# A change to a kernel

A Trainium2 kernel in raw Bass. Each change is traced through the code before it is run; then its result is given, and at the end why.

## The kernel

This version passes the check below. Parts that the changes do not touch are left out, as marked.

~~~python
from contextlib import ExitStack
import concourse.bass as bass
from concourse import mybir
F32 = mybir.dt.float32
F32R = mybir.dt.float32r
ALU = mybir.AluOpType
ACT = mybir.ActivationFunctionType
AX_X = mybir.AxisListType.X
P = 128
PATCH = 32
CH = 4
D1 = CH * PATCH * PATCH
HID = 192
EPS = 1e-5
EMBED = (96, 144, 192)
RATIO = (2, 3, 4)
FF = 768
def vit_block(nc, x, ln1_g, ln1_b, W_proj, b_proj, ln2_g, ln2_b, Wq, Wk, Wv, lambda_p, Wo, bo,
              w_fc, b_fc, w_out, b_out, alpha_e, alpha_r, out):
    B, _, IMG, _ = x.shape
    SIDE = IMG // PATCH
    NTOK = SIDE * SIDE
    BH = 32
    HALVES = B // BH
    TILES = HALVES * SIDE
    TT = SIDE * BH
    HEADS = lambda_p.shape[0]
    DH = HID // HEADS
    HQ = P // BH
    HPG = HEADS // HQ
    GW = HPG * DH
    G5 = 5
    KC = 8
    SLOTS = 4
    NK = D1 // P
    WC = 8
    NC = NK // KC
    NWC = NK // WC
    YW = 2 * HID + 2
    LO = HID + 2
    KH = HID // 2
    SSQ = 400
    MT = FF // P
    HT = SIDE * TT
    SCALE = float(DH) ** -0.5
# ... lines 46 to 52 stand in the diff
            return ctx.enter_context(nc.sbuf_tensor(name, shape, dt))
        def sem(name):
            return ctx.enter_context(nc.semaphore(name))
        xn = sb("xn", [P, 2, PATCH * IMG])
        xT = sb("xT", [P, SLOTS, KC * TT])
        xh = sb("xh", [P, SLOTS, KC, XW], F32R)
        xl = sb("xl", [P, SLOTS, KC, XW], F32R)
        wraw = sb("wraw", [P, NK, HID])
        whl = sb("whl", [P, NK, YW], F32R)
        squares = sb("squares", [P, PATCH * PATCH])
        oT = squares[:, 0:2 * NTOK * BH].rearrange("p (k n b) -> p k n b", k=2, n=NTOK)
        ssq = sb("ssq", [P, TILES * SIDE])
        rows = sb("rows", [NK, 2, P])
        rows2 = sb("rows2", [NK, 2, P])
        gb = sb("gb", [P, 2, NK])
        ident = sb("ident", [P, P])
        sel = sb("sel", [P, BH])
        ones = sb("ones", [P, TT])
        colsum = sb("colsum", [TT, HID])
        bias1 = sb("bias1", [TT, HID])
        bc = sb("bc", [TT, 5, HID])
        st = sb("st", [TT, 32])
# ... lines 75 to 88 stand in the diff
        oc = sb("oc", [P, NTOK, GW])
        hT2 = sb("hT2", [KH, 2, HT])
        w0T = sb("w0T", [KH, 2, FF])
        w1T = sb("w1T", [P, MT, HID])
        brow = sb("brow", [MT, P])
        b0 = sb("b0", [P, MT])
        al = sb("al", [P, 6])
        msk = sb("msk", [P, 3, 3, MT])
        cf = sb("cf", [P, 3, MT])
        cb = sb("cb", [P, 3])
        flat = wraw[:, :, :].rearrange("p a b -> p (a b)")
# ... lines 100 to 105 stand in the diff
        ps = ctx.enter_context(nc.psum_tensor("ps", [P, 8, 512], F32))
# ... lines 107 to 116 stand in the diff
        small_in = sem("small_in")
        at_in = [sem(f"at_in{i}") for i in range(HALVES)]
        out_done = sem("out_done")
        zeroed, ident_ok, sel_ok, ones_ok, msk_ok = (sem("zeroed"), sem("ident_ok"), sem("sel_ok"),
                                                     sem("ones_ok"), sem("msk_ok"))
        rows_ok = sem("rows_ok")
        rowsT_ok, gb_ok, betaW_ok = sem("rowsT_ok"), sem("gb_ok"), sem("betaW_ok")
        wg_ok, wh_ok, wl_ok = sem("wg_ok"), sem("wh_ok"), sem("wl_ok")
        xT_ok, xh_ok, xl_ok, sq_ok = sem("xT_ok"), sem("xh_ok"), sem("xl_ok"), sem("sq_ok")
        chunk_done, y_ok, y_read = sem("chunk_done"), sem("y_ok"), sem("y_read")
        var_ok, std_ok = sem("var_ok"), sem("std_ok")
        hn_ok, tr_ok, hT_ok, qkv_ps_ok, qkv_ok = (sem("hn_ok"), sem("tr_ok"), sem("hT_ok"),
                                                  sem("qkv_ps_ok"), sem("qkv_ok"))
        sc_ok, exp_ok, oc_ok, oT_ps_ok, oT_ok = (sem("sc_ok"), sem("exp_ok"), sem("oc_ok"),
                                                 sem("oT_ps_ok"), sem("oT_ok"))
        wo_ps_ok, h1_ok = sem("wo_ps_ok"), sem("h1_ok")
        hn2_ok, tr2_ok, hT2_ok = sem("hn2_ok"), sem("tr2_ok"), sem("hT2_ok")
        fc_ok, gelu_ok, pj_ok, res_ok = sem("fc_ok"), sem("gelu_ok"), sem("pj_ok"), sem("res_ok")
        prep_ps, prep_sb, wsc_ok, w1_ok, b0_ok = (sem("prep_ps"), sem("prep_sb"), sem("wsc_ok"),
                                                  sem("w1_ok"), sem("b0_ok"))
        lam_ok, cf_ok, fb_ok, bo_ok, fbadd_ok = (sem("lam_ok"), sem("cf_ok"), sem("fb_ok"),
                                                 sem("bo_ok"), sem("fbadd_ok"))
        wlp_ok, x1s_ok, cs_ok, csb_ok, zero_ok = (sem("wlp_ok"), sem("x1s_ok"), sem("cs_ok"), sem("csb_ok"),
                                                  sem("zero_ok"))
        pprod_ok, pprod_used, mix_ok, heads_out = sem("pprod_ok"), sem("pprod_used"), sem("mix_ok"), sem("heads_out")
        dve_step, act_step, pool_step = sem("dve_step"), sem("act_step"), sem("pool_step")
        heads_dram = nc.dram_tensor("heads_dram", (HALVES, HQ, BH, NTOK, G5 * GW), F32, kind="Internal").ap()
# ... lines 144 to 150 left out
        def load_w(eng, k, cs):
            wv = W_proj.rearrange("(p q c) n -> c q p n", q=PATCH, c=CH)
            for c in cs:
                eng.dma_start(wraw[c * PATCH:(c + 1) * PATCH, k * WC:(k + 1) * WC, :],
                              wv[c, :, k * WC:(k + 1) * WC, :]).then_inc(w_in[k], 16)
        def qk(half, m, n0, nn, m0, mm):
            a, shape = at[half], [P, nn, mm, GW]
            return (a[:, n0:n0 + nn, m * GW:(m + 1) * GW].unsqueeze(2).to_broadcast(shape),
                    a[:, m0:m0 + mm, (2 + m) * GW:(3 + m) * GW].unsqueeze(1).to_broadcast(shape))
        def pv(half, i):
            shape = [P, SIDE, NTOK * HPG, DH]
            return (pr[:, 0, :].rearrange("p (n a) -> p n a", n=NTOK)[:, SIDE * i:SIDE * (i + 1)].unsqueeze(3)
                    .to_broadcast(shape),
                    vc[:, :, :].rearrange("p m (h d) -> p (m h) d", d=DH).unsqueeze(1).to_broadcast(shape))
        @block.sync
        def _(sp):
# ... lines 167 to 170 left out
            for k in range(1, NWC):
# ... lines 172 to 175 left out
            for kt in range(2):
                for w, a, n in ((Wq, 0, 2 * HID), (Wk, 2 * HID, 2 * HID), (Wv, 4 * HID, HID)):
                    sp.dma_start(wqkv[:, kt, a:a + n], w[kt * KH:(kt + 1) * KH, :]).then_inc(wqkv_in, 16)
            sp.wait_ge(zero_ok, 1)
# ... lines 180 to 182 left out
            sp.dma_start(al[:, 0:3], alpha_e.partition_broadcast(P)).then_inc(small_in, 16)
            sp.dma_start(al[:, 3:6], alpha_r.partition_broadcast(P)).then_inc(small_in, 16)
            for g in range(HQ):
                sp.dma_start(lam[g * BH:(g + 1) * BH, 0, :],
                             lambda_p[g * HPG:(g + 1) * HPG, 0, 0].partition_broadcast(BH)).then_inc(small_in, 16)
            sp.dma_start(brow[:, :], b_fc.rearrange("(t p) -> t p", p=P)).then_inc(small_in, 16)
            def send_heads(t):
                half, n0 = t // SIDE, (t % SIDE) * SIDE
                sp.wait_ge(qkv_ok, t + 1)
                for w in range(SIDE):
                    sp.dma_start(heads_dram[half, :, :, n0 + w, :].rearrange("g b e -> b g e"),
# ... lines 194 to 196 left out
                sp.dma_start(at[half][:, n0:n0 + SIDE, :],
                             heads_dram[half, :, :, n0:n0 + SIDE, :].rearrange("g b n e -> (g b) n e"))\
                    .then_inc(at_in[half], 16)
            for t in range(TILES):
                if t + 2 < TILES:
# ... lines 202 to 204 left out
                if t + 2 == TILES:
# ... lines 206 to 211 left out
            send_heads(TILES - 1)
            for t in range(TILES):
                sp.wait_ge(res_ok, t + 1)
                half, hrow = t // SIDE, t % SIDE
                for w in range(SIDE):
                    sp.dma_start(out[half * BH:(half + 1) * BH, hrow * SIDE + w, :],
                                 h0[w * BH:(w + 1) * BH, t, :]).then_inc(out_done, 16)
            sp.wait_ge(out_done, 16 * SIDE * TILES)
        @block.gpsimd
        def _(pool):
            pool.memset(ident[:, :], 0.0).then_inc(zeroed, 1)
            pool.wait_ge(zeroed, 1)
            pool.affine_select(out=ident[:, :], in_=ident[:, :], compare_op=ALU.not_equal, fill=1.0, base=0,
                               pattern=[[-1, P]], channel_multiplier=1).then_inc(ident_ok, 1)
            pool.memset(msk[:, :, :, :], 1.0).then_inc(zeroed, 1)
            pool.wait_ge(zeroed, 2)
            for i, e in enumerate(EMBED):
# ... lines 229 to 239 stand in the diff
                    pool.tensor_tensor(xl[:, kc, :, 0:TT], xT[:, kc, :].rearrange("p (k t) -> p k t", t=TT),
                                       xh[:, kc, :, 0:TT].bitcast(F32), ALU.subtract).then_inc(xl_ok, 1)
            items = [0]
            def item(out, in0, in1):
                i = items[0]
                items[0] += 1
                if i >= 2:
                    pool.wait_ge(pprod_used, i - 1)
                pool.tensor_tensor(out(pprod[i % 2]), in0, in1, ALU.mult).then_inc(pprod_ok, 1)
            def scores(t):
                half = t // SIDE
                pool.wait_ge(at_in[half], 16 * (t % SIDE + 1))
                for n0, nn, m0, mm in PIECES[t % SIDE]:
                    item(lambda b: b[:, 0:nn * mm * GW].rearrange("p (n m e) -> p n m e", n=nn, m=mm),
                         *qk(half, 1, n0, nn, m0, mm))
# ... lines 255 to 271 stand in the diff
            for k, e1 in enumerate(EMBED):
                v = wfc[:, :, e0:e1]
                pool.tensor_tensor(v, v, cf[:, k, :].unsqueeze(2).to_broadcast([P, MT, e1 - e0]),
                                   ALU.mult).then_inc(wsc_ok, 1)
                e0 = e1
            def residual_bo(t):
                pool.wait_ge(hn_ok, t + 1)
                pool.tensor_tensor(h0[:, t, :], h0[:, t, :], bc[:, 3, :], ALU.add).then_inc(bo_ok, 1)
            def residual_fb(t):
                pool.wait_ge(fb_ok, 3)
                pool.wait_ge(hn2_ok, t + 1)
# ... lines 283 to 290 stand in the diff
            scores(5)
            pool.wait_ge(prep_sb, 7)
            e0 = 0
            for k, e1 in enumerate(EMBED):
                v = w1T[:, :, e0:e1]
                pool.tensor_tensor(v, v, cf[:, k, :].unsqueeze(2).to_broadcast([P, MT, e1 - e0]),
                                   ALU.mult).then_inc(w1_ok, 1)
                e0 = e1
            for t in range(SIDE):
                residual_fb(t)
            values(1)
            for t in range(SIDE, TILES):
                residual_fb(t)
# ... lines 304 to 313 stand in the diff
                if c >= SLOTS:
                    act.wait_ge(chunk_done, c - SLOTS + 1)
                act.activation(xh[:, kc, :, 0:TT], xT[:, kc, :].rearrange("p (k t) -> p k t", t=TT),
                               ACT.Copy).then_inc(xh_ok, 1)
            def square(t):
                act.wait_ge(x_in[t % 2], 64 * (t // 2 + 1))
# ... lines 320 to 325 left out
            def hT_copy(t):
                act.wait_ge(tr_ok, t + 1)
                act.activation(hT[:, :, :].rearrange("p k t -> p (k t)"), TR[0:KH, 0:2 * TT],
                               ACT.Copy).then_inc(hT_ok, 1)
            def qkv_copy(t):
                act.wait_ge(qkv_ps_ok, t + 1)
                if t:
                    act.wait_ge(heads_out, 16 * SIDE * t)
# ... lines 334 to 353 stand in the diff
            split_high(0, 1)
            high_w(2)
            split_high(0, 2)
            high_w(3)
            split_high(0, 3)
            square(0)
# ... lines 360 to 364 left out
            for t in range(TILES):
                for _ in range(3):
                    sqrt_()
                if t >= 1:
                    qkv_copy(t - 1)
                if t + 2 < TILES:
                    split_high(t + 2, 0)
                    split_high(t + 2, 1)
                hT_copy(t)
                if t + 2 < TILES:
                    split_high(t + 2, 2)
# ... lines 376 to 381 stand in the diff
                act.wait_ge(prep_ps, i + 1)
                src = PREP[i % 4]
                if i < 4:
                    a, n = (0, 4 * P) if i % 2 == 0 else (4 * P, 2 * P)
                    act.activation(w0T[:, i // 2, a:a + n], src[0:KH, 0:n], ACT.Copy).then_inc(prep_sb, 1)
                elif i < 7:
                    a = 2 * (i - 4)
                    act.activation(w1T[:, a:a + 2, :].rearrange("p t e -> p (t e)"), src[:, 0:2 * HID],
# ... lines 390 to 397 stand in the diff
                    src = OTB[i][0:GW, 0:SIDE * P].rearrange("p (n k g b) -> p g k n b", k=2, g=2, b=BH)
# ... lines 399 to 423 stand in the diff
            def step(ins):
                n[0] += 1
# ... lines 426 to 435 stand in the diff
                    c = NC * t + kc
                    if c >= SLOTS:
                        dve.wait_ge(xl_ok, c - SLOTS + 1)
                    w = KC * TT
# ... lines 440 to 447 stand in the diff
                dve.wait_ge(y_ok, t + 1)
                if t == 0:
# ... lines 450 to 477 stand in the diff
            def sum_items(out, view):
                used[0] += 1
                dve.wait_ge(pprod_ok, used[0])
                dve.tensor_reduce(out, view(pprod[(used[0] - 1) % 2]), AX_X, ALU.add).then_inc(pprod_used, 1)
                dve.wait_ge(pprod_used, used[0])
# ... lines 483 to 495 stand in the diff
                                           q, k, ALU.mult))
                    step(dve.tensor_reduce(out(0), view(prod), AX_X, ALU.add))
                    sum_items(out(1), view)
# ... lines 499 to 505 stand in the diff
            def softmax_mix(half):
                e = by_row(pr[:, :, :])
                dve.wait_ge(exp_ok, half + 1)
                step(dve.tensor_reduce(mx[:, :, :], e.rearrange("p a m h -> p a h m"), AX_X, ALU.add))
                step(dve.reciprocal(mx[:, :, :], mx[:, :, :]))
                dve.wait_ge(lam_ok, 1)
                r1 = mx[:, NTOK:2 * NTOK, :]
                step(dve.tensor_tensor(r1, r1, lam[:, 1, :].unsqueeze(1).to_broadcast([P, NTOK, HPG]), ALU.mult))
                step(dve.tensor_tensor(e, e, mx[:, :, :].unsqueeze(2).to_broadcast([P, 2 * NTOK, NTOK, HPG]),
                                       ALU.mult))
                step(dve.tensor_copy(vc[:, :, :], at[half][:, :, 4 * GW:5 * GW]))
                dve.tensor_tensor(pr[:, 0, :], pr[:, 0, :], pr[:, 1, :], ALU.subtract).then_inc(mix_ok, 1)
                dve.wait_ge(mix_ok, half + 1)
            def values(half):
                if half:
                    dve.wait_ge(oT_ps_ok, 3)
                def view(b):
                    return b.rearrange("p (n m e) -> p n e m", n=SIDE, m=NTOK)
                def products(i):
                    w, v = pv(half, i)
                    step(dve.tensor_tensor(prod.rearrange("p (n a d) -> p n a d", n=SIDE, d=DH), w, v, ALU.mult))
                products(0)
                dve.tensor_reduce(oc[:, 0:SIDE, :], view(prod), AX_X, ALU.add).then_inc(oc_ok, 1)
                dve.wait_ge(oc_ok, 2 * half + 1)
                sum_items(oc[:, SIDE:2 * SIDE, :], view)
# ... lines 531 to 556 stand in the diff
            dve.memset(xl[:, :, :, TT:XW].bitcast(F32), 0.0).then_inc(ones_ok, 1)
            dve.wait_ge(rows_in, 32)
            dve.tensor_copy(rows2[:, :, :].rearrange("p i (c q) -> p i q c", c=CH),
                            rows[:, :, :].rearrange("p i (q c) -> p i q c", c=CH)).then_inc(rows_ok, 1)
# ... lines 561 to 586 stand in the diff
            dve.wait_ge(msk_ok, 9)
            for j in range(3):
                step(dve.tensor_scalar(msk[:, :, j, :], msk[:, :, j, :], al[:, 3 + j:4 + j], None, ALU.mult))
            step(dve.tensor_tensor(cf[:, :, :], msk[:, :, 0, :], msk[:, :, 1, :], ALU.add))
            step(dve.tensor_tensor(cf[:, :, :], cf[:, :, :], msk[:, :, 2, :], ALU.add))
            for i in range(3):
                step(dve.tensor_scalar(cf[:, i, :], cf[:, i, :], al[:, i:i + 1], None, ALU.mult))
            step(dve.tensor_tensor(cf[:, 1, :], cf[:, 1, :], cf[:, 2, :], ALU.add))
            dve.tensor_tensor(cf[:, 0, :], cf[:, 0, :], cf[:, 1, :], ALU.add).then_inc(cf_ok, 1)
            step(dve.tensor_reduce(cb[:, 0:1], al[:, 3:6], AX_X, ALU.add))
            step(dve.tensor_scalar(al[:, 0:3], al[:, 0:3], cb[:, 0:1], None, ALU.mult))
            step(dve.tensor_tensor(al[:, 1:2], al[:, 1:2], al[:, 2:3], ALU.add))
            step(dve.tensor_tensor(al[:, 0:1], al[:, 0:1], al[:, 1:2], ALU.add))
            e0 = 0
            for k, e1 in enumerate(EMBED):
                dve.tensor_scalar(bc[:, 4, e0:e1], bc[:, 4, e0:e1], al[0:TT, k:k + 1], None,
                                  ALU.mult).then_inc(fb_ok, 1)
                e0 = e1
            turn(2)
            embed_norm(1)
            turn(3)
            embed_norm(2)
            turn(4)
            scores(0)
            embed_norm(3)
            turn(5)
            scores(1)
            embed_norm(4)
# ... lines 615 to 636 stand in the diff
        def _(pe):
            pe.wait_ge(ident_ok, 1)
            pe.wait_ge(rows_ok, 1)
            for i in range(2):
# ... lines 641 to 653 stand in the diff
                    c = NC * t + k // KC
                    if k % KC == 0:
                        pe.wait_ge(xl_ok, c + 1)
# ... lines 657 to 663 stand in the diff
                              stop=False)
                    last = pe.matmul(y[0:TT + 1, 0:LO], xl[:, k // KC, k % KC, 0:TT + 1], whl[:, k, 0:LO],
                                     start=False, stop=(k == NK - 1))
                    if k % KC == KC - 1:
                        last.then_inc(chunk_done, 1)
            def sum_squares(t):
                pe.wait_ge(sq_ok, SIDE * (t + 1))
                pe.wait_ge(sel_ok, 1)
                for w in range(SIDE):
                    last = pe.matmul(Y[t % 2][w * BH:(w + 1) * BH, SSQ:SSQ + 1], sel[:, :],
                                     ssq[:, SIDE * t + w:SIDE * t + w + 1], start=True, stop=True)
                last.then_inc(y_ok, 1)
            def turn_rows(t):
                pe.wait_ge(hn_ok, t + 1)
# ... lines 678 to 684 stand in the diff
                pe.wait_ge(hT_ok, t + 1)
                if t == 0:
                    pe.wait_ge(wqkv_in, 16 * 6)
                else:
                    pe.wait_ge(qkv_ok, t)
                w = wqkv[:, :, :].rearrange("p k (g h e) -> p k h g e", g=G5, h=HQ)
                for b in range(2):
                    for k in range(2):
# ... lines 693 to 699 stand in the diff
                    project(t, (0, NK // 4))
                    pe.wait_ge(cs_ok, 1)
                    pe.matmul(PSM[0:TT, 0:HID], ones[TT:TT + 1, :], csrow, start=True, stop=True).then_inc(csb_ok, 1)
                project(t, (NK // 4 if t == 1 else 0, 3 * NK // 4))
                turn_rows(t - 1)
                project(t, (3 * NK // 4, NK))
                sum_squares(t)
                heads(t - 1)
            turn_rows(TILES - 1)
            heads(TILES - 1)
            pe.wait_ge(y_read, TILES)
            for i in range(8):
# ... lines 712 to 714 left out
                if i < 4:
# ... lines 716 to 718 left out
                    for j, m in enumerate(ts):
                        last = pe.transpose(dst[0:KH, j * P:(j + 1) * P],
                                            wfc[:, m, (i // 2) * KH:(i // 2 + 1) * KH], ident[:, :])
                elif i < 7:
                    for j in range(2):
                        m = 2 * (i - 4) + j
                        for k in range(2):
                            a = j * HID + k * KH
                            last = pe.transpose(dst[:, a:a + KH], wpj[:, k, m * P:(m + 1) * P], ident[0:KH, 0:KH])
                else:
                    pe.wait_ge(small_in, 16 * 7)
                    last = pe.transpose(dst[:, 0:MT], brow[:, :], ident[0:MT, 0:MT])
                last.then_inc(prep_ps, 1)
            def post(half):
# ... lines 733 to 739 stand in the diff
                        last = pe.transpose(OTB[i][0:GW, j * P:(j + 1) * P], oc[:, SIDE * i + j, :], ident[:, :])
                    last.then_inc(oT_ps_ok, 1)
                pe.wait_ge(wo_in, 16 * HQ)
# ... lines 743 to 791 stand in the diff
        'L0_attn_Wq', 'L0_attn_Wk', 'L0_attn_Wv', 'L0_attn_lambda_p', 'L0_attn_Wo', 'L0_attn_bo', 'L0_ffn_w_fc',
        'L0_ffn_b_fc', 'L0_ffn_w_proj', 'L0_ffn_b_proj', 'L0_ffn_alpha_e', 'L0_ffn_alpha_r']
_OUTS = [((64, 9, 192), 'float32')]
def kernel(**inputs):
    import numpy as _np
# ... lines 797 to 812 left out
~~~

## The check

Each version is built for the chip and then run in the instruction-level simulator with its race detector on. The run must end, and the outputs must be finite and agree with the reference within bounds. A version can fail by a data race, a semaphore race, a deadlock, NaN or inf, wrong values, a read of memory that it has not written, or a refusal by the build. The simulator fills memory that was never written with NaN and refuses most reads of bytes that still belong to an earlier tile.

## Change 1, to the kernel above

~~~diff
--- before.py
+++ after.py
@@ -46,7 +46,8 @@
     XW = TT + 2
     PIECE = SIDE * NTOK * GW
     PIECES = [[(0, 3, 0, 3)], [(3, 3, 0, 6), (0, 3, 3, 3)], [(6, 3, 0, 9), (0, 6, 6, 3)]]
-    ITEMS = sum(len(p) for p in PIECES) + 1
+    VAR, STD, RSTD, MEAN = 10, 13, 16, 20
+    VALUED = (sum(len(p) for p in PIECES) + len(PIECES[0]) + 1, 2 * (sum(len(p) for p in PIECES) + 1))
     ctx = ExitStack()
     with ctx:
         def sb(name, shape, dt=F32):
@@ -75,14 +76,14 @@
         t1 = sb("t1", [TT, HID])
         t2 = sb("t2", [TT, HID])
         h0 = sb("h0", [TT, TILES, HID])
-        hn = sb("hn", [TT, 2, HID])
+        hn = sb("hn", [TT, SIDE, HID])
         hT = sb("hT", [KH, 2, TT])
         wqkv = sb("wqkv", [KH, 2, G5 * HID])
         wo = sb("wo", [P, 2, HID])
         qkv = sb("qkv", [TT, HQ * G5 * GW])
         at = [sb(f"at{i}", [P, NTOK, G5 * GW]) for i in range(HALVES)]
         vc = sb("vc", [P, NTOK, GW])
-        sc = sb("sc", [P, 2, NTOK * NTOK * HPG])
+        warm = sb("warm", [P, 2])
         pr = sb("pr", [P, 2, NTOK * NTOK * HPG])
         mx = sb("mx", [P, 2 * NTOK, HPG])
         lam = sb("lam", [P, 2, HPG])
@@ -100,6 +101,9 @@
         prod = flat[:, 0:PIECE]
         pprod = [flat[:, (1 + i) * PIECE:(2 + i) * PIECE] for i in range(2)]
         csrow = flat[TT:TT + 1, 3 * PIECE:3 * PIECE + HID]
+        sc0 = 3 * PIECE + HID
+        SW = 2 * NTOK * NTOK * HPG
+        sc = [flat[:, sc0 + i * SW:sc0 + (i + 1) * SW].rearrange("p (a s) -> p a s", a=2) for i in range(HALVES)]
         wfc = xn[:, 0, 0:MT * HID].rearrange("p (t e) -> p t e", t=MT)
         wpj = xn[0:KH, 0, MT * HID:MT * HID + 2 * FF].rearrange("p (k h) -> p k h", k=2)
         gT = xn[:, 1, 0:MT * HT].rearrange("p (m t) -> p m t", m=MT)
@@ -107,10 +111,11 @@
         Y = [ps[:, 0, :], ps[:, 1, :]]
         QK = [ps[:, 2, :], ps[:, 3, :]]
         TR = ps[:, 4, :]
-        WOB = [ps[:, 5, :], ps[:, 7, :]]
+        WOB = [ps[:, 5, :], ps[:, 7, :], ps[:, 6, :]]
+        TRB = [TR[:, 0:HID], ps[:, 0, 0:HID], ps[:, 1, 0:HID]]
         PB, PSM = ps[:, 7, :], ps[:, 6, :]
         PREP = [ps[:, 0, :], ps[:, 1, :], ps[:, 6, :], ps[:, 7, :]]
-        OTB = [ps[:, 0, :], ps[:, 1, :], ps[:, 6, :]]
+        OTB = [ps[:, 0, :], ps[:, 1, :], ps[:, 4, :]]
         rows_in, w_in = sem("rows_in"), [sem(f"w_in{c}") for c in range(NWC)]
         x_in = [sem(f"x_in{i}") for i in range(2)]
         bc_in, wqkv_in, wo_in, ffn_in = sem("bc_in"), sem("wqkv_in"), sem("wo_in"), sem("ffn_in")
@@ -229,11 +234,6 @@
                 for j, r in enumerate(RATIO):
                     pool.affine_select(out=msk[:, i, j, :], in_=msk[:, i, j, :], compare_op=ALU.is_gt, fill=0.0,
                                        base=r * e, pattern=[[-P, MT]], channel_multiplier=-1).then_inc(msk_ok, 1)
-            def low_w(k):
-                pool.wait_ge(wh_ok, k + 1)
-                s = slice(k * WC, (k + 1) * WC)
-                pool.tensor_tensor(whl[:, s, LO:YW], wraw[:, s, :], whl[:, s, 0:HID].bitcast(F32),
-                                   ALU.subtract).then_inc(wlp_ok, 1)
             def low_x(t, *kcs):
                 for kc in kcs or range(NC):
                     pool.wait_ge(xh_ok, NC * t + kc + 1)
@@ -255,17 +255,13 @@
             def values(half):
                 pool.wait_ge(mix_ok, half + 1)
                 item(lambda b: b.rearrange("p (n a d) -> p n a d", n=SIDE, d=DH), *pv(half, 1))
-            low_x(0, 0)
-            low_w(1)
-            low_x(0, 1)
-            low_x(0, 2)
-            low_w(3)
-            low_x(0, 3)
+            low_x(0)
             low_x(1)
             for t in range(2, TILES):
-                low_x(t)
-                if t < TILES - 1:
-                    scores(t - 2)
+                low_x(t, 0, 1)
+                if t >= SIDE:
+                    scores(t - SIDE)
+                low_x(t, 2, 3)
             pool.wait_ge(cf_ok, 1)
             pool.wait_ge(ffn_in, 32)
             e0 = 0
@@ -283,8 +279,8 @@
                 pool.tensor_tensor(h0[:, t, :], h0[:, t, :], bc[:, 4, :], ALU.add).then_inc(fbadd_ok, 1)
             for t in range(SIDE):
                 residual_bo(t)
+            scores(3)
             values(0)
-            scores(3)
             scores(4)
             for t in range(SIDE, TILES):
                 residual_bo(t)
@@ -304,10 +300,10 @@
         @block.scalar
         def _(act):
             lns = [0]
-            def sqrt_():
+            def sqrt_(tiles=1):
                 lns[0] += 1
                 act.wait_ge(var_ok, lns[0])
-                act.activation(st[:, 17:18], st[:, 16:17], ACT.Sqrt).then_inc(std_ok, 1)
+                act.activation(st[:, STD:STD + tiles], st[:, VAR:VAR + tiles], ACT.Sqrt).then_inc(std_ok, 1)
             def split_high(t, kc):
                 c = NC * t + kc
                 act.wait_ge(xT_ok, c + 1)
@@ -334,20 +330,23 @@
                 w = 2 * G5 * GW
                 act.activation(qkv[:, 0:w], QK[0][0:TT, 0:w], ACT.Copy).then_inc(act_step, 1)
                 act.activation(qkv[:, w:2 * w], QK[1][0:TT, 0:w], ACT.Copy).then_inc(qkv_ok, 1)
-            def high_w(k):
-                act.wait_ge(wg_ok, k + 1)
-                s = slice(k * WC, (k + 1) * WC)
-                act.activation(whl[:, s, 0:HID], wraw[:, s, :], ACT.Copy).then_inc(wh_ok, 1)
+            def high_w(c):
+                act.wait_ge(w_in[c], 64)
+                for k in range(c * WC, (c + 1) * WC):
+                    act.activation(whl[:, k, 0:HID], wraw[:, k, :], ACT.Copy, scale=gb[:, 0, k:k + 1]).then_inc(wh_ok, 1)
+            def table(func):
+                act.activation(warm[0:1, 1:2], warm[0:1, 0:1], func).then_inc(act_step, 1)
             def exp_(half):
                 act.wait_ge(sc_ok, half + 1)
-                act.activation(pr[:, :, :].rearrange("p a b -> p (a b)"), sc[:, :, :].rearrange("p a b -> p (a b)"),
+                act.activation(pr[:, :, :].rearrange("p a b -> p (a b)"), sc[half].rearrange("p a b -> p (a b)"),
                                ACT.Exp, scale=SCALE).then_inc(exp_ok, 1)
             load_w(act, 0, (2, 3))
             load_x(act, 0, (2, 3))
             for k in range(1, NWC):
                 load_w(act, k, (2, 3))
             act.wait_ge(zero_ok, 2)
-            act.activation(st[0:1, 20:21], st[0:1, 21:22], ACT.Sqrt).then_inc(act_step, 1)
+            table(ACT.Sqrt)
+            act.wait_ge(gb_ok, 1)
             high_w(0)
             split_high(0, 0)
             high_w(1)
@@ -376,6 +375,8 @@
                     square(t + 2)
                     split_high(t + 2, 3)
                 if t == TILES - 1:
+                    act.wait_ge(small_in, 16 * 7)
+                    act.activation(lam[:, 1, :], lam[:, 0, :], ACT.Exp).then_inc(lam_ok, 1)
                     exp_(0)
                     qkv_copy(t)
             for i in range(8):
@@ -390,8 +391,7 @@
                                    ACT.Copy).then_inc(prep_sb, 1)
                 else:
                     act.activation(b0[:, :], src[:, 0:MT], ACT.Copy).then_inc(prep_sb, 1)
-            act.wait_ge(small_in, 16 * 7)
-            act.activation(lam[:, 1, :], lam[:, 0, :], ACT.Exp).then_inc(lam_ok, 1)
+            table(ACT.Sqrt)
             def attention_out(half):
                 for i in range(SIDE):
                     act.wait_ge(oT_ps_ok, SIDE * half + i + 1)
@@ -399,25 +399,28 @@
                     for g in range(2):
                         act.activation(oT[64 * g:64 * g + GW, :, SIDE * i:SIDE * (i + 1), :], src[:, g],
                                        ACT.Copy).then_inc(oT_ok, 1)
+                sqrt_(SIDE)
+                table(ACT.Gelu_apprx_tanh)
                 for i in range(SIDE):
-                    sqrt_()
                     act.wait_ge(tr2_ok, SIDE * half + i + 1)
                     act.activation(hT2[:, :, i * TT:(i + 1) * TT],
-                                   TR[0:KH, 0:2 * TT].rearrange("p (k t) -> p k t", k=2),
+                                   TRB[i][0:KH, :].rearrange("p (k t) -> p k t", k=2),
                                    ACT.Copy).then_inc(hT2_ok, 1)
-            def hidden(half):
+            def hidden(half, *ms):
                 act.wait_ge(b0_ok, 1)
-                for m in range(MT):
+                for m in ms:
                     act.wait_ge(fc_ok, MT * half + m + 1)
                     if half:
                         act.wait_ge(pj_ok, SIDE)
                     act.activation(gT[:, m, :], QK[m % 2][:, 0:HT], ACT.Gelu_apprx_tanh,
                                    bias=b0[:, m:m + 1]).then_inc(gelu_ok, 1)
             attention_out(0)
+            hidden(0, 0, 1, 2)
             exp_(1)
-            hidden(0)
+            hidden(0, 3, 4, 5)
+            table(ACT.Sqrt)
             attention_out(1)
-            hidden(1)
+            hidden(1, *range(MT))
         @block.vector
         def _(dve):
             n = [0]
@@ -426,10 +429,10 @@
                 ins.then_inc(dve_step, 1)
                 dve.wait_ge(dve_step, n[0])
             lns = [0]
-            def rstd():
+            def rstd(tiles=1):
                 lns[0] += 1
                 dve.wait_ge(std_ok, lns[0])
-                step(dve.reciprocal(st[:, 18:19], st[:, 17:18]))
+                step(dve.reciprocal(st[:, RSTD:RSTD + tiles], st[:, STD:STD + tiles]))
             def turn(t, *kcs):
                 dve.wait_ge(x_in[t % 2], 64 * (t // 2 + 1))
                 for kc in kcs or range(NC):
@@ -440,8 +443,8 @@
                     dve.transpose(xT[:, kc, :], xn[:, t % 2, kc * w:(kc + 1) * w]).then_inc(xT_ok, 1)
             def row_norm(src):
                 step(dve.bn_stats(st[:, 0:6], src))
-                step(dve.bn_aggr(st[:, 6:8], st[:, 0:6]))
-                dve.tensor_scalar(st[:, 16:17], st[:, 7:8], EPS, None, ALU.add).then_inc(var_ok, 1)
+                step(dve.bn_aggr(st[:, MEAN:MEAN + 2], st[:, 0:6]))
+                dve.tensor_scalar(st[:, VAR:VAR + 1], st[:, MEAN + 1:MEAN + 2], EPS, None, ALU.add).then_inc(var_ok, 1)
                 rstd()
             def embed_norm(t):
                 y = Y[t % 2]
@@ -450,28 +453,29 @@
                     step(dve.tensor_copy(csrow, y[TT:TT + 1, 0:HID]))
                     dve.tensor_tensor(csrow, csrow, y[TT:TT + 1, LO:YW], ALU.add).then_inc(cs_ok, 1)
                     dve.wait_ge(bc_in, 16 * 5)
+                    dve.wait_ge(betaW_ok, NWC)
                     dve.tensor_tensor(bias1[:, :], bc[:, 0, :], PB[0:TT, 0:HID], ALU.add)
                     dve.wait_ge(csb_ok, 1)
                     step(dve.tensor_copy(colsum[:, :], PSM[0:TT, 0:HID]))
                 step(dve.tensor_scalar(st[:, 8:9], y[0:TT, HID:HID + 1], -1.0 / D1, None, ALU.mult))
                 step(dve.tensor_scalar(st[:, 9:10], st[:, 8:9], st[:, 8:9], EPS, ALU.mult, ALU.subtract))
-                dve.scalar_tensor_tensor(out=st[:, 16:17], in0=y[0:TT, SSQ:SSQ + 1], scalar=1.0 / D1,
+                dve.scalar_tensor_tensor(out=st[:, VAR:VAR + 1], in0=y[0:TT, SSQ:SSQ + 1], scalar=1.0 / D1,
                                          in1=st[:, 9:10], op0=ALU.mult, op1=ALU.subtract).then_inc(var_ok, 1)
                 step(dve.scalar_tensor_tensor(out=t1[:, :], in0=colsum[:, :], scalar=st[:, 8:9],
                                               in1=y[0:TT, 0:HID], op0=ALU.mult, op1=ALU.add))
                 dve.tensor_tensor(t2[:, :], t1[:, :], y[0:TT, LO:YW], ALU.add).then_inc(y_read, 1)
                 rstd()
                 dve.wait_ge(y_read, t + 1)
-                step(dve.scalar_tensor_tensor(out=t1[:, :], in0=t2[:, :], scalar=st[:, 18:19], in1=bias1[:, :],
+                step(dve.scalar_tensor_tensor(out=t1[:, :], in0=t2[:, :], scalar=st[:, RSTD:RSTD + 1], in1=bias1[:, :],
                                               op0=ALU.mult, op1=ALU.add))
                 row_norm(t1[:, :])
-                step(dve.tensor_scalar(t2[:, :], t1[:, :], st[:, 6:7], st[:, 18:19], ALU.subtract, ALU.mult))
+                step(dve.tensor_scalar(t2[:, :], t1[:, :], st[:, MEAN:MEAN + 1], st[:, RSTD:RSTD + 1], ALU.subtract, ALU.mult))
                 step(dve.tensor_tensor(t1[:, :], t2[:, :], bc[:, 1, :], ALU.mult))
                 step(dve.tensor_tensor(h0[:, t, :], t1[:, :], bc[:, 2, :], ALU.add))
                 row_norm(h0[:, t, :])
                 if t >= 2:
                     dve.wait_ge(tr_ok, t - 1)
-                dve.tensor_scalar(hn[:, t % 2, :], h0[:, t, :], st[:, 6:7], st[:, 18:19], ALU.subtract,
+                dve.tensor_scalar(hn[:, t % SIDE, :], h0[:, t, :], st[:, MEAN:MEAN + 1], st[:, RSTD:RSTD + 1], ALU.subtract,
                                   ALU.mult).then_inc(hn_ok, 1)
                 dve.wait_ge(hn_ok, t + 1)
             used = [0]
@@ -483,13 +487,11 @@
             def scores(t):
                 half = t // SIDE
                 dve.wait_ge(at_in[half], 16 * (t % SIDE + 1))
-                if half:
-                    dve.wait_ge(exp_ok, half)
                 for n0, nn, m0, mm in PIECES[t % SIDE]:
                     def view(b):
                         return b[:, 0:nn * mm * GW].rearrange("p (n a d) -> p n a d", n=nn, d=DH)
                     def out(m):
-                        return sc[:, m, :].rearrange("p (n a) -> p n a", n=NTOK)[:, n0:n0 + nn,
+                        return sc[half][:, m, :].rearrange("p (n a) -> p n a", n=NTOK)[:, n0:n0 + nn,
                                                                                 m0 * HPG:(m0 + mm) * HPG]
                     q, k = qk(half, 0, n0, nn, m0, mm)
                     step(dve.tensor_tensor(prod[:, 0:nn * mm * GW].rearrange("p (n m e) -> p n m e", n=nn, m=mm),
@@ -499,7 +501,7 @@
             def by_row(v):
                 return v.rearrange("p a (n m h) -> p (a n) m h", n=NTOK, m=NTOK)
             def softmax_max(half):
-                s = by_row(sc[:, :, :])
+                s = by_row(sc[half])
                 step(dve.tensor_reduce(mx[:, :, :], s.rearrange("p a m h -> p a h m"), AX_X, ALU.max))
                 dve.tensor_tensor(s, s, mx[:, :, :].unsqueeze(2).to_broadcast([P, 2 * NTOK, NTOK, HPG]),
                                   ALU.subtract).then_inc(sc_ok, 1)
@@ -531,26 +533,31 @@
                 products(2)
                 dve.tensor_reduce(oc[:, 2 * SIDE:NTOK, :], view(prod), AX_X, ALU.add).then_inc(oc_ok, 1)
                 dve.wait_ge(oc_ok, 2 * half + 2)
-            def attn_residual_norm(t):
-                dve.wait_ge(wo_ps_ok, t + 1)
-                dve.wait_ge(bo_ok, t + 1)
-                dve.tensor_tensor(h0[:, t, :], h0[:, t, :], WOB[t % 2][0:TT, 0:HID], ALU.add).then_inc(h1_ok, 1)
-                dve.wait_ge(h1_ok, t + 1)
-                row_norm(h0[:, t, :])
-                if t >= 2:
-                    dve.wait_ge(tr2_ok, t - 1)
-                dve.tensor_scalar(hn[:, t % 2, :], h0[:, t, :], st[:, 6:7], st[:, 18:19], ALU.subtract,
-                                  ALU.mult).then_inc(hn2_ok, 1)
-                dve.wait_ge(hn2_ok, t + 1)
+            def attn_residual_norm(half):
+                for i in range(SIDE):
+                    t = SIDE * half + i
+                    dve.wait_ge(wo_ps_ok, t + 1)
+                    dve.wait_ge(bo_ok, t + 1)
+                    dve.tensor_tensor(h0[:, t, :], h0[:, t, :], WOB[i][0:TT, 0:HID], ALU.add).then_inc(h1_ok, 1)
+                    dve.wait_ge(h1_ok, t + 1)
+                    step(dve.bn_stats(st[:, 0:6], h0[:, t, :]))
+                    step(dve.bn_aggr(st[:, MEAN + 2 * i:MEAN + 2 * i + 2], st[:, 0:6]))
+                mv = st[:, MEAN:MEAN + 2 * SIDE].rearrange("p (i s) -> p s i", s=2)
+                dve.tensor_scalar(st[:, VAR:VAR + SIDE], mv[:, 1, :], EPS, None, ALU.add).then_inc(var_ok, 1)
+                rstd(SIDE)
+                for i in range(SIDE):
+                    t = SIDE * half + i
+                    dve.tensor_scalar(hn[:, i, :], h0[:, t, :], mv[:, 0, i:i + 1], st[:, RSTD + i:RSTD + i + 1],
+                                      ALU.subtract, ALU.mult).then_inc(hn2_ok, 1)
             def ffn_residual(t):
                 dve.wait_ge(pj_ok, t + 1)
                 dve.wait_ge(fbadd_ok, t + 1)
-                dve.tensor_tensor(h0[:, t, :], h0[:, t, :], WOB[t % 2][0:TT, 0:HID], ALU.add).then_inc(res_ok, 1)
+                dve.tensor_tensor(h0[:, t, :], h0[:, t, :], WOB[t % SIDE][0:TT, 0:HID], ALU.add).then_inc(res_ok, 1)
             dve.wait_ge(ident_ok, 1)
             dve.tensor_reduce(sel[:, :], ident[:, :].rearrange("p (c b) -> p b c", b=BH), AX_X,
                               ALU.add).then_inc(sel_ok, 1)
             dve.memset(wo[:, :, :], 0.0).then_inc(zero_ok, 1)
-            dve.memset(st[:, :], 1.0).then_inc(zero_ok, 1)
+            dve.memset(warm[:, :], 1.0).then_inc(zero_ok, 1)
             dve.memset(ones[:, :], 1.0).then_inc(ones_ok, 1)
             dve.memset(whl[:, :, HID:LO].bitcast(F32), 1.0).then_inc(ones_ok, 1)
             dve.memset(xh[:, :, :, TT:XW].bitcast(F32), 1.0).then_inc(ones_ok, 1)
@@ -561,26 +568,15 @@
             dve.wait_ge(rowsT_ok, 1)
             dve.tensor_copy(gb[:, :, :].rearrange("p a b -> p (a b)"), TR[:, 0:2 * NK]).then_inc(gb_ok, 1)
             dve.wait_ge(gb_ok, 1)
-            def gamma_w(k):
-                dve.wait_ge(betaW_ok, k + 1)
-                s = slice(k * WC, (k + 1) * WC)
-                dve.tensor_tensor(wraw[:, s, :], wraw[:, s, :],
-                                  gb[:, 0, s].unsqueeze(2).to_broadcast([P, WC, HID]), ALU.mult).then_inc(wg_ok, 1)
-            def low_w(k):
-                dve.wait_ge(wh_ok, k + 1)
-                s = slice(k * WC, (k + 1) * WC)
-                dve.tensor_tensor(whl[:, s, LO:YW], wraw[:, s, :], whl[:, s, 0:HID].bitcast(F32),
-                                  ALU.subtract).then_inc(wl_ok, 1)
-            gamma_w(0)
-            turn(0, 0)
-            gamma_w(1)
-            low_w(0)
-            turn(0, 1)
-            gamma_w(2)
-            turn(0, 2)
-            gamma_w(3)
-            turn(0, 3)
-            low_w(2)
+            def low_w(c):
+                for k in range(c * WC, (c + 1) * WC):
+                    dve.wait_ge(wh_ok, k + 1)
+                    dve.scalar_tensor_tensor(out=whl[:, k, LO:YW], in0=wraw[:, k, :], scalar=gb[:, 0, k:k + 1],
+                                             in1=whl[:, k, 0:HID].bitcast(F32), op0=ALU.mult,
+                                             op1=ALU.subtract).then_inc(wl_ok, 1)
+            for c in range(NWC):
+                turn(0, c)
+                low_w(c)
             turn(1)
             embed_norm(0)
             dve.wait_ge(small_in, 16 * 7)
@@ -615,22 +611,20 @@
             scores(2)
             softmax_max(0)
             embed_norm(5)
+            scores(3)
             softmax_mix(0)
             values(0)
-            scores(3)
             scores(4)
+            attn_residual_norm(0)
             dve.wait_ge(prep_sb, 8)
             dve.tensor_tensor(b0[:, :], b0[:, :], cf[:, 0, :], ALU.mult).then_inc(b0_ok, 1)
             scores(5)
             softmax_max(1)
-            for t in range(SIDE):
-                attn_residual_norm(t)
             softmax_mix(1)
-            values(1)
             for t in range(SIDE):
                 ffn_residual(t)
-            for t in range(SIDE, TILES):
-                attn_residual_norm(t)
+            values(1)
+            attn_residual_norm(1)
             for t in range(SIDE, TILES):
                 ffn_residual(t)
         @block.tensor
@@ -641,13 +635,12 @@
                 last = pe.transpose(TR[:, i * NK:(i + 1) * NK], rows2[:, i, :], ident[0:NK, 0:NK])
             last.then_inc(rowsT_ok, 1)
             pe.wait_ge(gb_ok, 1)
-            for k in range(NK):
-                if k % WC == 0:
-                    pe.wait_ge(w_in[k // WC], 64)
-                last = pe.matmul(PB[0:TT, 0:HID], gb[:, 1, k:k + 1].to_broadcast([P, TT]), wraw[:, k, :],
-                                 start=(k == 0), stop=(k == NK - 1))
-                if k % WC == WC - 1:
-                    last.then_inc(betaW_ok, 1)
+            def beta_w(c):
+                pe.wait_ge(w_in[c], 64)
+                for k in range(c * WC, (c + 1) * WC):
+                    last = pe.matmul(PB[0:TT, 0:HID], gb[:, 1, k:k + 1].to_broadcast([P, TT]), wraw[:, k, :],
+                                     start=(k == 0), stop=(k == NK - 1))
+                last.then_inc(betaW_ok, 1)
             def project(t, upto):
                 y = Y[t % 2]
                 for k in range(*upto):
@@ -657,7 +650,7 @@
                     if k == 0 and t >= 2:
                         pe.wait_ge(y_read, t - 1)
                     if t == 0 and k % WC == 0:
-                        pe.wait_ge((wl_ok, wlp_ok)[k // WC % 2], k // WC // 2 + 1)
+                        pe.wait_ge(wl_ok, k + WC)
                     if t == 0 and k == 0:
                         pe.wait_ge(ones_ok, 4)
                     pe.matmul(y[0:TT + 1, 0:YW], xh[:, k // KC, k % KC, 0:TT + 1], whl[:, k, :], start=(k == 0),
@@ -678,7 +671,7 @@
                 if t:
                     pe.wait_ge(hT_ok, t)
                 for k in range(2):
-                    last = pe.transpose(TR[0:KH, k * TT:(k + 1) * TT], hn[:, t % 2, k * KH:(k + 1) * KH],
+                    last = pe.transpose(TR[0:KH, k * TT:(k + 1) * TT], hn[:, t % SIDE, k * KH:(k + 1) * KH],
                                         ident[0:TT, 0:TT])
                 last.then_inc(tr_ok, 1)
             def heads(t):
@@ -693,7 +686,13 @@
                         last = pe.matmul(QK[b][0:TT, 0:2 * G5 * GW],
                                          hT[:, k, :], w[:, k, 2 * b:2 * b + 2], start=(k == 0), stop=(k == 1))
                 last.then_inc(qkv_ps_ok, 1)
-            project(0, (0, NK))
+            beta_w(0)
+            beta_w(1)
+            project(0, (0, KC))
+            beta_w(2)
+            project(0, (KC, 2 * KC))
+            beta_w(3)
+            project(0, (2 * KC, NK))
             sum_squares(0)
             for t in range(1, TILES):
                 if t == 1:
@@ -733,7 +732,7 @@
                 pe.wait_ge(prep_sb, 8)
                 for i in range(SIDE):
                     if i == 1:
-                        pe.wait_ge(pprod_used, ITEMS * (half + 1))
+                        pe.wait_ge(pprod_used, VALUED[half])
                     else:
                         pe.wait_ge(oc_ok, 2 * half + (1 if i == 0 else 2))
                     for j in range(SIDE):
@@ -743,49 +742,44 @@
                 for i in range(SIDE):
                     t = SIDE * half + i
                     pe.wait_ge(oT_ok, 2 * (t + 1))
-                    if i >= 2:
-                        pe.wait_ge(h1_ok, t - 1)
-                    if half and i < 2:
-                        pe.wait_ge(res_ok, SIDE)
+                    if half:
+                        pe.wait_ge(res_ok, i + 1)
                     for k in range(2):
-                        last = pe.matmul(WOB[t % 2][0:TT, 0:HID],
+                        last = pe.matmul(WOB[i][0:TT, 0:HID],
                                          oT[:, k, SIDE * i:SIDE * (i + 1), :].rearrange("p n b -> p (n b)"),
                                          wo[:, k, :], start=(k == 0), stop=(k == 1))
                     last.then_inc(wo_ps_ok, 1)
+                pe.wait_ge(oT_ok, 2 * SIDE * (half + 1))
+                if half == 0:
+                    pe.wait_ge(hT_ok, TILES)
                 for i in range(SIDE):
-                    t = SIDE * half + i
-                    pe.wait_ge(hn2_ok, t + 1)
-                    if t:
-                        pe.wait_ge(hT2_ok, t)
-                    else:
-                        pe.wait_ge(hT_ok, TILES)
+                    pe.wait_ge(hn2_ok, SIDE * half + i + 1)
                     for k in range(2):
-                        last = pe.transpose(TR[0:KH, k * TT:(k + 1) * TT], hn[:, t % 2, k * KH:(k + 1) * KH],
+                        last = pe.transpose(TRB[i][0:KH, k * TT:(k + 1) * TT], hn[:, i, k * KH:(k + 1) * KH],
                                             ident[0:TT, 0:TT])
                     last.then_inc(tr2_ok, 1)
                 pe.wait_ge(hT2_ok, SIDE * (half + 1))
-                for m in range(MT):
-                    if m >= 2:
+                if half == 0:
+                    pe.wait_ge(qkv_ok, TILES)
+                def first(m):
+                    if MT * half + m >= 2:
                         pe.wait_ge(gelu_ok, MT * half + m - 1)
-                    elif half:
-                        pe.wait_ge(gelu_ok, MT)
-                    else:
-                        pe.wait_ge(qkv_ok, TILES)
                     for k in range(2):
                         last = pe.matmul(QK[m % 2][:, 0:HT], w0T[:, k, m * P:(m + 1) * P], hT2[:, k, :],
                                          start=(k == 0), stop=(k == 1))
                     last.then_inc(fc_ok, 1)
-                pe.wait_ge(gelu_ok, MT * (half + 1))
+                pe.wait_ge(h1_ok, SIDE * (half + 1))
                 pe.wait_ge(w1_ok, 3)
-                for i in range(SIDE):
-                    t = SIDE * half + i
-                    pe.wait_ge(h1_ok, min(SIDE * (half + 1), t + 3))
-                    if i >= 2:
-                        pe.wait_ge(res_ok, t - 1)
-                    for m in range(MT):
-                        last = pe.matmul(WOB[t % 2][0:TT, 0:HID], gT[:, m, i * TT:(i + 1) * TT], w1T[:, m, :],
+                first(0)
+                for m in range(MT):
+                    if m + 1 < MT:
+                        first(m + 1)
+                    pe.wait_ge(gelu_ok, MT * half + m + 1)
+                    for i in range(SIDE):
+                        last = pe.matmul(WOB[i][0:TT, 0:HID], gT[:, m, i * TT:(i + 1) * TT], w1T[:, m, :],
                                          start=(m == 0), stop=(m == MT - 1))
-                    last.then_inc(pj_ok, 1)
+                        if m == MT - 1:
+                            last.then_inc(pj_ok, 1)
             post(0)
             post(1)
 _INS = ['x', 'L0_tok_ln1_g', 'L0_tok_ln1_b', 'L0_tok_W_proj', 'L0_tok_b_proj', 'L0_tok_ln2_g', 'L0_tok_ln2_b',
~~~

### Trace

1. Hunks in order.
   - Constants: `VAR, STD, RSTD, MEAN = 10, 13, 16, 20`; `VALUED` replaces `ITEMS`.
   - Buffers: `hn` gets 3 slots, `sc` moves into `flat` (two copies), and `warm` is new.
   - PSUM: `WOB` uses banks 5, 7, 6; `TRB` uses 4, 0, 1; `OTB[2]` goes from bank 6 to 4.
   - Pool: `low_w` is removed, and `scores` and `values` move.
   - ACT: `sqrt_(tiles)`; `high_w` scales by `gb` and waits on `w_in`; `table`; `lam` moves earlier; `hidden` is split around `exp_(1)`.
   - DVE: `gamma_w` is gone, `low_w` is fused, `attn_residual_norm(half)` is batched, and the tail is reordered.
   - PE: `beta_w` interleaves with `project(0)`; `post` gets three WOB accumulators.

2. Space. With NTOK 9, SIDE is 3, IMG 96, TT 96 and GW 48. `hn` grows by 768 B and `warm` adds 8 B. `sc` frees 648 B times HPG. Growth is 128 B at most, so no full sum is needed.

3. Does `sc` fit in `flat`? PIECE = 3*9*48 = 1296 and sc0 = 3888+192 = 4080. Two copies take 324*HPG elements: 972 at HPG 3, ending at 5052, and at HPG 6 still 6024. `flat` holds 32*192 = 6144. HEADS is not printed; any HPG up to 6 fits.

4. Who still reads `wraw` when scratch is written? `csrow` covers blocks 20 and 21 on partition 96, and its write comes before `dve.wait_ge(betaW_ok, NWC)`. However, `dve.wait_ge(y_ok, t + 1)` precedes it. `y_ok` comes from `sum_squares(0)`, behind all `beta_w` matmuls on PE, and matmuls complete in program order. ACT's reads were awaited through `wh_ok`. DVE's last reads raised `wl_ok` to 32, which PE awaited before project(0)'s last chunk. Pool first writes `pprod` after `at_in[0]`, which descends from `qkv_ok`, later than all of that. Ordered.

5. Weight split. ACT waits `w_in[c]` at 64 (four DMAs of 16) and `gb_ok` 1, then increments `wh_ok` once per k. DVE waits k+1 and raises `wl_ok`. PE waits `k + WC`: 8, 16, 24, 32. W*g − high(W*g) is the same low part as before. The scale `gb[:, 0, k:k + 1]` is a [P,1] pointer, which ACTIVATE takes, and `scalar_tensor_tensor` likewise has a pointer scalar and two SBUF tensors starting at partition 0. Legal.

6. Start-up order. DVE runs turn(0,0), low_w(0), turn(0,1). ACT runs high_w(0), split(0,0), high_w(1). PE runs beta_w(0), beta_w(1), project chunk 0. Each wait points at earlier work of the other queue. PB (bank 7) accumulates while Y[0] (bank 0) has its own group; different banks, so `start` clears no foreign bits. `bias1` waits `betaW_ok` 4.

7. Can Pool's new position lock with DVE? At t=3 Pool does low_x(3,0,1), scores(0), low_x(3,2,3). DVE's turn(4) at kc=2 (c=18) wants `xl_ok` 15, behind Pool's scores(0). That is item 0, which has no `pprod_used` wait and needs only `at_in[0]` 16, from qkv_copy(0). It proceeds. At t=4, item 1 is free and item 2 wants used 1, from DVE scores(0), which precedes turn(5). At t=5, items 3 and 4 want used 2 and 3, from DVE scores(1), before embed_norm(4). low_x(5,0) needs chunk_done 17, which needs y_read 3 from embed_norm(2). No cycle. SP's loop waits are left out.

8. Item numbering. Scores 0–2 give items 0–4, scores(3) is 5, values(0) is 6, scores(4) is 7 and 8, scores(5) is 9 and 10, values(1) is 11. DVE consumes in the same order. VALUED = (5+1+1, 2*6) = (7, 12), exactly the consumption counts of the two values items.

9. `st`. Its memset is gone; is any column read first? Column 10 is written before ACT reads it, 13 by ACT, 16 by reciprocal, and 20–21 by `bn_aggr`. Batched: 10–12, 13–15, 16–18, 20–25, within 32 and disjoint from 0–5, 8 and 9. `mv` puts means at 20, 22, 24 and variances at 21, 23, 25. Var_ok counts are 18, 19, 20 on both sides. The table reads `warm[0:1, 0:1]`, whose memset gives `zero_ok` 2. Repeated writes of `warm[0:1, 1:2]` are all on ACT, with ACT's waits on `prep_ps`, `var_ok` and `fc_ok` between them, and nobody reads them.

10. `hn` slots. embed_norm(3) overwrites tile 0 after `tr_ok` 2. The tail of half 0 writes after `wo_ps_ok`, behind turn_rows(5) on PE. In half 1, `wo_ps_ok` 4 follows half 0's transposes. The Pool add to h0 waits for `hn2_ok`, raised by the instruction that reads h0.

11. Softmax reuse. DVE scores(3) writes sc[1] while exp_(0) may read sc[0]; these are disjoint. exp_(1) rewrites `pr` after `sc_ok` 2, issued after DVE values(0), which consumed Pool's item 6. `lam` waits `small_in` 112 = 7*16, and DVE waits `lam_ok`.

12. Banks in post(0). OTB in 0 and 1 follows `prep_sb` 8. Bank 4 was read by hT_copy(5), and heads(5) already waited `hT_ok` 6. TRB writes follow `oT_ok` 6. WOB second use waits `h1_ok` 3. In half 1, OTB follows `hT2_ok` 3, and wo matmuls wait `res_ok` 1, 2, 3 by bank. No reader shares a bank with a live write.

13. MLP loop. first(2) waits gelu 1. Half 1's first(0) waits 5, the reader of m=4 in QK[0], and first(1) waits 6. gT reads wait m+1, and gT rewrites wait `pj_ok` 3. Three groups sit in three banks, with start at m=0 and stop at m=5.

14. Tail cycle? ACT gives gelu 0–2, then exp_(1) needs `sc_ok` 2. DVE reaches softmax_max(1) after attn_residual_norm(0) and scores(5). The norm needs sqrt_(3), placed before the tr2 copies. PE's `w1_ok` needs Pool past scores(5), which DVE consumes without needing PE's MLP. DVE then needs `pj_ok` 1–3 before values(1); ACT's gelu 3–5 follow exp_(1). `fbadd_ok` 3 precedes Pool's values(1). In ACT, the second sqrt_(3) follows oT copies that need values(1), already unblocked. It drains.

15. Weighing. No fault appears in the printed lines. The riskiest new access is the `csrow` and `sc` overlay on `wraw` now that PE reads it late; `dve.wait_ge(y_ok, t + 1)` closes it, with `betaW_ok` NWC behind. What remains uncertain is SP's unseen waits and the simulator's view of the `warm` rewrites. The forecast is a pass.

Verdict before the run: it passes the check (chance of passing: 87 in 100).

### Result

The version passed the check.

## Why change 1 passed

A near version failed with a data race:

~~~text
RaceCondition: Single-core race (core 0)
READ(oc) without proper synchronization with prior op WRITE(oc) which is DVE instruction #229, but this READ is only synchronized with DVE instructions through #228.
Prior Instruction I-1118 : DVE TensorReduce wait:S[pprod_ok]>=7 out=[dt.float32@oc_set+144:[[432, 128], [1, 144]]] in=[dt.float32@wraw_set+1296:[[6144, 128], [432, 3], [1, 48], [48, 9]]] op=AluOpType.add axis=AxisListType.X  update:S[pprod_used]++1
[cut]
~~~

From that version to this one:

~~~diff
--- before.py
+++ after.py
@@ -48,5 +48,5 @@
     PIECES = [[(0, 3, 0, 3)], [(3, 3, 0, 6), (0, 3, 3, 3)], [(6, 3, 0, 9), (0, 6, 6, 3)]]
     VAR, STD, RSTD, MEAN = 10, 13, 16, 20
-    ITEMS = sum(len(p) for p in PIECES) + 1
+    VALUED = (sum(len(p) for p in PIECES) + len(PIECES[0]) + 1, 2 * (sum(len(p) for p in PIECES) + 1))
     ctx = ExitStack()
     with ctx:
@@ -113,5 +113,5 @@
         TR = ps[:, 4, :]
         WOB = [ps[:, 5, :], ps[:, 7, :], ps[:, 6, :]]
-        TRB = [TR[:, 0:HID], TR[:, HID:2 * HID], ps[:, 0, 0:HID]]
+        TRB = [TR[:, 0:HID], ps[:, 0, 0:HID], ps[:, 1, 0:HID]]
         PB, PSM = ps[:, 7, :], ps[:, 6, :]
         PREP = [ps[:, 0, :], ps[:, 1, :], ps[:, 6, :], ps[:, 7, :]]
@@ -733,5 +733,5 @@
                 for i in range(SIDE):
                     if i == 1:
-                        pe.wait_ge(pprod_used, ITEMS * (half + 1))
+                        pe.wait_ge(pprod_used, VALUED[half])
                     else:
                         pe.wait_ge(oc_ok, 2 * half + (1 if i == 0 else 2))
~~~

The riskiest point is the PE read of the second third of `oc`. DVE writes it in `sum_items(oc[:, SIDE:2 * SIDE, :], view)`, whose only increment is on the cumulative `pprod_used`.

The change moves `scores(3)` ahead of `values(0)` on both Pool and DVE. The pieces of scores 0 to 2 make 1+2+2 = 5 items, `scores(3)` adds a sixth, and the values item becomes the seventh. `VALUED[0]` is 5+1+1 = 7. `scores(4)`, `scores(5)` and `values(1)` add 2+2+1, so `VALUED[1]` is 12. `pe.wait_ge(pprod_used, VALUED[half])` therefore waits for the writer itself.

The near version kept `ITEMS * (half + 1)`, which is 6 for half 0, a value that the `scores(3)` reduction already supplies. The message names the unsynchronised write: a DVE TensorReduce waiting `pprod_ok` at 7, writing `oc` at offset 144 (SIDE*GW = 3*48), updating `pprod_used`. The PE transpose is the likely reader, since the message does not identify it. Before the change `values(0)` preceded `scores(3)`, so 6 was correct.

The rule comes from the code and the message: where a wait on a shared counter that rises by 1 is all that orders a read after a write, it must be at least the ordinal of the needed write.

The trace in hindsight. The forecast was right. Step 8 decided it: it numbered the items in the new order and found 7 and 12 to be "exactly the consumption counts of the two values items", which recounting confirms. It did not say that the old formula would give 6 for half 0.

Step 15 ranked the `csrow` and `sc` overlay as the riskiest access. The near run shows that the moved values item was a place where this rewrite really broke. Steps 3 and 7 rested partly on unprinted parts, the HEADS value and SP's waits. The pass settles the doubts about space in the build, and in the simulator those about the waits and the repeated `warm` writes; it settles nothing about how these run on the chip.

To carry over. When work items that share one cumulative semaphore are reordered, recount the ordinal of the write each consumer needs, separately for each half, and compare it with every wait constant on that semaphore.
